# A change to a kernel

A Trainium2 kernel in raw Bass. Each change is traced through the code before it is run; then its result is given, and at the end why.

## The inputs

From the reference program:

~~~python
kernel_name = 'mk_flamingo_gated_d1_seqx_r8_f29c62'
~~~

The reference program's inputs, by name, type and shape:

~~~text
x: float32 [16, 128, 128]
ctx_1024: float32 [16, 77, 128]
g_xattn: float32 [1]
g_ffn: float32 [1]
L0_xattn_Wq: float32 [128, 128]
L0_xattn_Wkv: float32 [128, 256]
L0_xattn_Wproj: float32 [128, 128]
L0_xattn_q_gamma: float32 [8]
L0_xattn_k_gamma: float32 [8]
L0_ffn_Wg: float32 [128, 8]
L0_ffn_bg: float32 [8]
L0_ffn_W1: float32 [8, 128, 512]
L0_ffn_b1: float32 [8, 512]
L0_ffn_W3: float32 [8, 128, 512]
L0_ffn_b3: float32 [8, 512]
L0_ffn_W2: float32 [8, 512, 128]
L0_ffn_b2: float32 [8, 128]
~~~

## The kernel

This version passes the check below. Parts that the changes do not touch are left out, as marked.

~~~python
import concourse.bass as bass
from concourse import mybir
from concourse.alu_op_type import AluOpType as ALU
from contextlib import ExitStack
P = 128
NBATCH = 16
D = 128
HEADS = 16
HD = D // HEADS
KEYS = 77
FF = 512
EXPERTS = 8
CB = 4
CHUNKS = NBATCH // CB
CT = CB * P
FB = FF // P
UNITS = EXPERTS * FB
HG = 4
GROUPS = HEADS // HG
SLOT = 32
VW = HD + 1
VG = 8
VS = VG * VW
# ... lines 24 to 57 stand in the diff
def first_phase():
    return Phase(0, None, 0, ALONE)
# ... lines 60 to 63 left out
def build(nc, x, ctx_in, gx, gf, Wq, Wkv, Wproj, qg, kg, Wg, bg, W1, b1, W3, b3, W2, b2, consts, out):
    f32, f32r = mybir.dt.float32, mybir.dt.float32r
    i32, u32 = mybir.dt.int32, mybir.dt.uint32
    ACT, AX = mybir.ActivationFunctionType, mybir.AxisListType
    with ExitStack() as stack:
        def sb(name, shape, dt=f32):
            return stack.enter_context(nc.sbuf_tensor(name, shape, dt))
# ... lines 71 to 75 left out
        hmask = cst[:, P:P + HG]
# ... lines 77 to 80 left out
        sel = sb("sel", [SLOT, EXPERTS], f32r)
        acc = sb("acc", [P, CT])
# ... lines 83 to 87 left out
        wg = sb("wg", [D, 2, EXPERTS], f32r)
        EW = 3 * FF
        w_hi = sb("w_hi", [P, EXPERTS, EW], f32r)
        w_lo = sb("w_lo", [P, EXPERTS, EW], f32r)
        b1_sb, b3_sb = sb("b1_sb", [P, UNITS]), sb("b3_sb", [P, UNITS])
        bg_sb = sb("bg_sb", [P, EXPERTS])
        WR = 3 * EXPERTS
        b2_raw, b2_d = sb("b2_raw", [WR, D]), sb("b2_d", [WR, D])
        b2_hi, b2_s = sb("b2_hi", [WR, D], f32r), sb("b2_s", [WR, D], f32r)
# ... lines 97 to 102 left out
        pad, one = sb("pad", [P, 1]), sb("one", [P, 1])
        stats = sb("stats", [P, CB, 6])
# ... lines 105 to 111 stand in the diff
        NR = CB * HEADS
        ss = sb("ss", [P, 2 * NR])
        nt1, nt2, rinv = sb("nt1", [P, 2 * NR]), sb("nt2", [P, 2 * NR]), sb("rinv", [P, 2 * NR])
        qn, qhi = sb("qn", [P, CT]), sq.bitcast(f32r)
        kn, khi = sb("kn", [KEYS, CT]), on[0:KEYS, :, :].rearrange("p b d -> p (b d)").bitcast(f32r)
        q_st = sb("q_st", [P, CB, HEADS, SLOT])
        k_st = q_st[0:KEYS]
        qTh = sb("qTh", [D, CT], f32r)
# ... lines 120 to 125 stand in the diff
        oa = sb("oa", [VS, 2 * P])
        rden = sb("rden", [P, HEADS])
        oh, ol = xh, xl
        x2h, x2l = sb("x2h", [D, CT], f32r), sb("x2l", [D, CT], f32r)
        lg, ex, pr = sb("lg", [P, CB, EXPERTS]), sb("ex", [P, CB, EXPERTS]), sb("pr", [P, CB, EXPERTS])
        r4, s4 = sb("r4", [P, CB]), sb("s4", [P, CB])
        top = sb("top", [P, CB, 8])
# ... lines 133 to 136 left out
        c_st = sb("c_st", [P, CB, SLOT])
        cT = sb("cT", [SLOT, CT], f32r)
# ... lines 139 to 147 stand in the diff
        y = bank("y")
        score = [bank("score0"), bank("score1")]
        mix = bank("mix")
# ... lines 151 to 155 left out
        w_hi_done, w_lo_done = sem("w_hi_done"), sem("w_lo_done")
        init_done, tanh_done, b2_hi_done = sem("init_done"), sem("tanh_done"), sem("b2_hi_done")
        gk_done = sem("gk_done")
        link_s = sem("link_s")
        mix_full, mix_free = sem("mix_full"), sem("mix_free")
# ... lines 161 to 164 left out
        qn_done, kn_done, qhi_done, khi_done = sem("qn_done"), sem("kn_done"), sem("qhi_done"), sem("khi_done")
        qdup_done, kdup_done, klo_done = sem("qdup_done"), sem("kdup_done"), sem("klo_done")
        kbd_done, va_done = sem("kbd_done"), sem("va_done")
        pv_half = sem("pv_half")
        shift_done, on_done, oh_done, x1_done = sem("shift_done"), sem("on_done"), sem("oh_done"), sem("x1_done")
        xn2_done, x2h_done = sem("xn2_done"), sem("x2h_done")
        lg_done, ex_done, cst_done = sem("lg_done"), sem("ex_done"), sem("cst_done")
        up_full, gt_full = sem("up_full"), sem("gt_full")
        sil_done, h_done, hh_done, hl_done = sem("sil_done"), sem("h_done"), sem("hh_done"), sem("hl_done")
        y_part, y_free, acc_done, f_full = sem("y_part"), sem("y_free"), sem("acc_done"), sem("f_full")
        block = stack.enter_context(nc.Block())
        def mix_at(ph, name):
            return ph.base + (ph.order.index(name) + 1)
        def mix_before(ph, name):
            return ph.base + ph.order.index(name)
        def score_at(c, kind, b, g):
            return len(SCORE) * c + SCORE[(kind, b, g)] + 1
        def score_bank(kind, b, g):
# ... lines 183 to 188 stand in the diff
        def _(sp):
            sp.dma_start(cst[:, :], consts).then_inc(cst_in, 16)
            sp.dma_start(wq_raw[:, :], Wq).then_inc(small_in, 16)
            sp.dma_start(wkv_raw[:, :], Wkv).then_inc(small_in, 16)
# ... lines 193 to 213 left out
            def load(c):
# ... lines 215 to 221 stand in the diff
                sp.sem_inc(outb_free, 1)
# ... lines 223 to 230 left out
        def _(pool):
            def same(dst, src):
                ones = one[0:src.shape[0], :]
                while len(ones.shape) < len(src.shape):
                    ones = ones.unsqueeze(1)
                return nc.gpsimd.tensor_tensor(dst, src, ones.to_broadcast(list(src.shape)), ALU.mult)
            def split(e):
                pool.wait_ge(w_hi_done, e + 1)
                nc.gpsimd.tensor_tensor(w_lo[:, e, :], w_raw[:, e % 2, :], w_hi[:, e, :].bitcast(f32),
# ... lines 240 to 306 stand in the diff
            act.wait_ge(small_in, 64)
            nc.scalar.copy(wq[:, 0, :], wq_raw[:, :]).then_inc(small_hi, 1)
            nc.scalar.copy(wkv[:, 0, :], wkv_raw[:, :]).then_inc(small_hi, 1)
# ... lines 310 to 315 left out
            nc.scalar.copy(b2_hi[:, :], b2_raw[:, :]).then_inc(b2_hi_done, 1)
            def split(e):
                act.wait_ge(w_in[e % 2], 48 * (e // 2 + 1))
# ... lines 319 to 326 stand in the diff
                        k = score_bank("sc", b, j)
                        act.wait_ge(score_full, score_at(c, "sc", b, j))
                        if b >= 1 and j == 0:
                            act.wait_ge(pv_half, CB * c + b)
                        if b >= 1 and j == 2:
# ... lines 332 to 341 stand in the diff
                    nc.scalar.copy(xh[:, :], mix[:, :]).then_inc(xh_done, 1)
                elif n == "q":
                    nc.scalar.activation(sq[:, :], mix[:, :], ACT.Square).then_inc(qsq_done, 1)
# ... lines 345 to 360 left out
                elif n[:2] == "qS":
                    b = int(n[2:])
                    nc.scalar.copy(qsT[:, b % 2, :, :].rearrange("p i t -> p (i t)"),
                                   mix[:, :]).then_inc(mix_free, 1)
                elif n[:2] == "pv":
# ... lines 366 to 422 stand in the diff
            ve.memset(q_st[:, :, :, :], 0.0).then_inc(init_done, 1)
            ve.memset(c_st[:, :, :], 0.0).then_inc(init_done, 1)
            ve.memset(va[:, :, :, :], 0.0).then_inc(init_done, 1)
            dve.wait_ge(init_done, 3)
            for g in range(2):
# ... lines 428 to 433 stand in the diff
            dve.wait_ge(init_done, 4)
            ve.scalar_tensor_tensor(out=gk[:, :], in0=gk[:, :], scalar=float(HD) ** -0.5, in1=gq[:, :],
                                    op0=ALU.mult, op1=ALU.mult).then_inc(gk_done, 1)
# ... lines 437 to 443 left out
            for k, (raw, hi, lo) in enumerate([(wq_raw[:, :], wq[:, 0, :], wq[:, 1, :]),
# ... lines 445 to 448 left out
                ve.tensor_tensor(lo, raw, hi.bitcast(f32), ALU.subtract).then_inc(small_lo, 1)
            links = [0]
            def link(c, ins):
# ... lines 452 to 466 stand in the diff
                link(c, ve.tensor_scalar(t1.bitcast(i32), v.bitcast(i32), 1, None, ALU.logical_shift_right))
                link(c, ve.tensor_scalar(dst.bitcast(i32), t1.bitcast(i32), -1.0, float(MAGIC), ALU.mult, ALU.add))
# ... lines 469 to 491 left out
            def heads(ap):
                return ap.rearrange("p (h d) -> p h d", d=HD)
            ROOTS = (ss[:, :], rinv[:, :], nt1[:, :], nt2[:, :])
            def attn(ph, n):
# ... lines 496 to 505 left out
                elif n == "xT":
                    dve.wait_ge(xh_done, c + 1)
# ... lines 508 to 514 stand in the diff
                                     ALU.subtract).then_inc(mix_free, 1)
                elif n == "kv1":
# ... lines 517 to 530 stand in the diff
                                               rk[:, b * HEADS:(b + 1) * HEADS].unsqueeze(2)
                                               .to_broadcast([KEYS, HEADS, HD]), ALU.mult)
# ... lines 533 to 535 left out
                elif n == "qn":
                    ve.tensor_tensor(heads(qn[:, :]), heads(qr[:, :]),
                                     rinv[:, 0:NR].unsqueeze(2).to_broadcast([P, NR, HD]), ALU.mult).then_inc(qn_done, 1)
                    dve.wait_ge(kn_done, c + 1)
# ... lines 540 to 561 stand in the diff
                        ve.tensor_reduce(q_st[:, b, HG * g:HG * (g + 1), 3 * HD], src, AX.X, ALU.max,
# ... lines 563 to 578 left out
                elif n == "proj":
                    dve.wait_ge(mix_full, mix_at(ph, "proj"))
                    dve.wait_ge(tanh_done, 1)
                    ve.scalar_tensor_tensor(out=x1_chunk(c), in0=mix[:, :], scalar=gates[:, 0:1],
                                            in1=xc[:, :, :].rearrange("p b d -> p (b d)"),
# ... lines 584 to 596 stand in the diff
                                 ALU.add).then_inc(mix_free, 1)
                dve.wait_ge(mix_free, mix_at(ph, "gate"))
# ... lines 599 to 604 stand in the diff
                link(c, ve.tensor_tensor(pr[:, :, :], ex[:, :, :],
                                         r4[:, :].unsqueeze(2).to_broadcast([P, CB, EXPERTS]), ALU.mult))
                hold()
                for b in range(CB):
                    ins = ve.max(top[:, b, :], pr[:, b, :])
                link(c, ins)
                hold()
                for b in range(CB):
# ... lines 613 to 618 stand in the diff
                link(c, ve.tensor_tensor(top[:, :, 0:2], top[:, :, 0:2],
                                         r4[:, :].unsqueeze(2).to_broadcast([P, CB, 2]), ALU.mult))
                io = iota.unsqueeze(1).to_broadcast([P, CB, EXPERTS])
                for k, e in enumerate((e1, e2)):
                    link(c, ve.tensor_tensor(e[:, :, :], io, topf[:, :, k:k + 1].to_broadcast([P, CB, EXPERTS]),
                                             ALU.is_equal))
                    link(c, ve.tensor_tensor(e[:, :, :], e[:, :, :],
                                             top[:, :, k:k + 1].to_broadcast([P, CB, EXPERTS]), ALU.mult))
                link(c, ve.tensor_tensor(e1[:, :, :], e1[:, :, :], e2[:, :, :], ALU.add))
                link(c, ve.tensor_copy(chi[:, :, :], e1[:, :, :]))
                ve.tensor_copy(c_st[:, :, 0:EXPERTS], chi[:, :, :].bitcast(f32))
                ve.tensor_copy(c_st[:, :, 2 * EXPERTS:3 * EXPERTS], chi[:, :, :].bitcast(f32))
                ve.tensor_tensor(c_st[:, :, EXPERTS:2 * EXPERTS], e1[:, :, :], chi[:, :, :].bitcast(f32),
                                 ALU.subtract).then_inc(cst_done, 1)
            def weigh_y(ph, e):
                c = ph.ffn
                dve.wait_ge(y_part, UNITS * c + FB * (e + 1))
                dve.wait_ge(mix_free, mix_at(ph, f"w{e}"))
                if e == 0:
                    dve.wait_ge(outb_free, c + 1)
# ... lines 639 to 654 stand in the diff
                dve.wait_ge(f_full, c + 1)
# ... lines 656 to 678 stand in the diff
            pe.wait_ge(cst_in, 16)
            pe.wait_ge(small_hi, 5)
            pe.wait_ge(small_lo, 4)
            def three(dst, a_hi, a_lo, b_hi, b_lo, start=True, stop=True):
                nc.tensor.matmul(dst, a_hi, b_hi, start=start, stop=False)
                nc.tensor.matmul(dst, a_lo, b_hi, start=False, stop=False)
                return nc.tensor.matmul(dst, a_hi, b_lo, start=False, stop=stop)
            def turn(dst, src, n):
# ... lines 687 to 698 stand in the diff
                        k = score_bank(kind, b, g)
                        pe.wait_ge(score_free[k], score_before(c, kind, b, g))
# ... lines 701 to 728 left out
                elif n[:2] == "pv":
                    b = int(n[2:])
# ... lines 731 to 736 stand in the diff
                        last = turn(mix[:, b * P:(b + 1) * P], xn[:, b, :], P)
# ... lines 738 to 776 left out
                elif n[:2] == "oT":
                    for g in range(2):
                        last = turn(mix[:, g * VS:(g + 1) * VS], oa[:, g * P:(g + 1) * P], VS)
                elif n == "proj":
# ... lines 781 to 857 stand in the diff
    import concourse.bacc as bacc
# ... lines 859 to 861 left out
    sel = np.zeros((P, EXPERTS), np.float32)
    for e in range(EXPERTS):
        sel[e, e] = 1
        sel[e + EXPERTS, e] = 1
    consts = np.concatenate([
        np.eye(P, dtype=np.float32),
        (np.arange(P)[:, None] // HD % HG == np.arange(HG)[None, :]).astype(np.float32),
        np.tile(np.arange(EXPERTS, dtype=np.float32), (P, 1)),
        (np.arange(P)[:, None] < 2 * EXPERTS).astype(np.float32),
        (np.arange(P)[:, None] >= 2 * EXPERTS).astype(np.float32),
        sel], axis=1)
# ... lines 873 to 887 left out
~~~

## The check

Each version is built for the chip and then run in the instruction-level simulator with its race detector on. The run must end, and the outputs must be finite and agree with the reference within bounds. A version can fail by a data race, a semaphore race, a deadlock, NaN or inf, wrong values, a read of memory that it has not written, or a refusal by the build. The simulator fills memory that was never written with NaN and refuses most reads of bytes that still belong to an earlier tile.

## Change 1, to the kernel above

~~~diff
--- before.py
+++ after.py
@@ -24,34 +24,60 @@
 KVW = 2 * D
 LN_EPS, RMS_EPS, TOP_EPS = 1e-5, 1e-6, 1e-6
 MAGIC = 0x5F3759DF
-BESIDE = [
-    ["ln0"], ["ln1"], ["ln2", "xT"], ["q", "cT"], ["kv0"], ["kv1"], ["rs0"], ["rs1"],
-    ["rs2", "kn"], ["qn"], ["klo", "qT"], ["kT", "kS0"], ["kS1", "kS2"], ["kS3", "qlo"],
-    ["max0"], ["max1"], ["qS0", "sA0", "sB0"], ["qS1"],
-    ["sA1", "pv0", "sB1"], ["max2"], ["oT0", "qS2"],
-    ["sA2", "pv1", "sB2"], ["max3"], ["oT1", "qS3"],
-    ["sA3", "pv2", "sB3"], ["oT2"], ["pv3"], ["oT3"], ["oTT"], ["proj"], [], [],
-]
-STEPS = [n for names in BESIDE for n in names]
-ROUTE = ["x2T", "gate", "wT", "b2"]
-UNIT_GROUPS = {"max": range(4), "sA": range(0, 2), "sB": range(2, 4)}
-OWN = ["ln0", "ln1", "ln2", "rs0", "rs1", "rs2", "kn", "qn", "klo", "qlo"]
-def uses_mix(n):
-    return n not in OWN and n[:-1] not in UNIT_GROUPS
-ALONE = [n for n in STEPS if uses_mix(n)] + ROUTE
-BOTH = []
-for _t, _names in enumerate(BESIDE):
-    BOTH += [f"w{_t // FB}"] if _t % FB == 0 else []
-    BOTH += [n for n in _names if uses_mix(n)]
-BOTH += ROUTE
-LAST = [f"w{e}" for e in range(EXPERTS)]
+LAG = 3
+HB = LAG + 1
+PB = 3
+SCORES = (11.5, 14.5, 17.5, 20.5)
+AT = {
+    "cT": dict(pe=0.5, act=0.5, dve=0.6), "kv0": dict(pe=1.2, act=1.2), "kv1": dict(pe=2.0, act=2.0, dve=3.1),
+    "ln0": dict(dve=0.5), "ln1": dict(dve=1.0), "ln2": dict(dve=1.5),
+    "xT": dict(pe=2.8, act=3.0, dve=3.0), "q": dict(pe=4.0, act=4.0, dve=4.0),
+    "rs0": dict(dve=4.6), "rs1": dict(dve=5.0), "kn": dict(dve=5.6), "qn": dict(dve=6.0),
+    "qT": dict(pe=6.6, act=6.9), "kT": dict(pe=7.0, act=7.0),
+    "oTT": dict(pe=24.2, act=24.2, dve=24.2), "proj": dict(pe=25.0, dve=25.0),
+    "nrm": dict(dve=26.0), "ln3": dict(dve=27.0),
+    "x2T": dict(pe=28.2, act=28.2, dve=28.2), "gate": dict(pe=29.0, act=29.7, dve=29.0),
+    "top": dict(dve=30.2), "comb": dict(dve=30.6), "wT": dict(pe=31.8, act=31.8),
+}
+for _b in range(CB):
+    _u = SCORES[_b]
+    AT[f"klo{_b}"] = dict(dve=6.6 + 0.1 * _b)
+    AT[f"kS{_b}"] = dict(pe=7.6 + 0.6 * _b, act=7.7 + 0.6 * _b)
+    AT[f"qlo{_b}"] = dict(dve=_u - 1.7)
+    AT[f"mA{_b}"] = dict(pe=_u - 1.3, dve=_u - 1.2)
+    AT[f"mB{_b}"] = dict(pe=_u - 0.8, dve=_u - 0.8)
+    AT[f"qS{_b}"] = dict(pe=_u - 0.5, act=_u - 0.5)
+    AT[f"sA{_b}"] = dict(pe=_u, act=_u)
+    AT[f"sB{_b}"] = dict(pe=_u + 0.9, act=_u + 0.1)
+    AT[f"pv{_b}"] = dict(pe=_u + 2.0, act=_u + 2.1)
+    AT[f"oT{_b}"] = dict(pe=_u + 3.1, dve=_u + 3.1)
+    AT[f"kd{_b}"] = dict(pool=6.6 + 0.6 * _b)
+    AT[f"kb{_b}"] = dict(pool=(9.3, 12.0, 15.0, 18.0)[_b])
+    AT[f"va{_b}"] = dict(pool=_u + 0.2)
+    AT[f"qd{_b}"] = dict(pool=_u - 1.6)
+W_AT = (1.6, 5.6, 10.0, 12.6, 15.6, 18.6, 22.0, 26.6)
+SIDE = {f"w{_e}": dict(pe=_t, act=_t) for _e, _t in enumerate(W_AT)}
+SIDE["b2"] = dict(pe=2.6, act=2.6)
+ALL_MIX = ["cT", "kv0", "kv1", "xT", "q", "qT", "kT", "oTT", "proj", "x2T", "gate", "wT"] + \
+    [f"{n}{b}" for n in ("kS", "qS", "pv", "oT") for b in range(CB)]
+def steps_of(engine):
+    return sorted((t[engine], n) for n, t in AT.items() if engine in t)
+def due(ph, engine, slot, late):
+    first = slot + 0.5 * late
+    table = {**(AT if ph.attn is not None else {}), **(SIDE if ph.ffn is not None else {})}
+    return [n for t, n in sorted((t[engine], n) for n, t in table.items() if engine in t)
+            if first <= t + 1e-9 < first + 0.5]
+UNIT_GROUPS = {"mA": range(0, 2), "mB": range(2, 4), "sA": range(0, 2), "sB": range(2, 4)}
+ALONE = [n for _, n in steps_of("pe") if n in ALL_MIX]
+BOTH = [n for _, n in sorted((t["pe"], n) for n, t in {**AT, **SIDE}.items() if n in ALL_MIX or n in SIDE)]
+LAST = [n for _, n in sorted((t["pe"], n) for n, t in SIDE.items())]
 SCORE = {}
-for _n in STEPS:
+for _, _n in steps_of("pe"):
     for _g in UNIT_GROUPS.get(_n[:-1], ()):
-        SCORE[("max" if _n[:3] == "max" else "sc", int(_n[-1]), _g)] = len(SCORE)
+        SCORE[("max" if _n[0] == "m" else "sc", int(_n[-1]), _g)] = len(SCORE)
 NSCORE = len(SCORE) // 2
-SPLIT_AT = ["ln1", "xT", "cT", "kv1", "rs1", "qn", "kS1", "qlo"]
-NLINK = 66
+HIGH_AT = ["cT", "kv0", "kv1", "xT", "q", "kT", "kS1", "kS3"]
+NLINK = 67
 class Phase:
     def __init__(self, attn, ffn, base, order):
         self.attn, self.ffn, self.base, self.order = attn, ffn, base, order
@@ -105,7 +131,6 @@
         mv = sb("mv", [P, CB, 2])
         xn = sb("xn", [P, CB, D])
         xh, xl = sb("xh", [D, CT], f32r), sb("xl", [D, CT], f32r)
-        ch, cl = sb("ch", [D, CB * KEYS], f32r), sb("cl", [D, CB * KEYS], f32r)
         qr, sq = sb("qr", [P, CT]), xn[:, :, :].rearrange("p b d -> p (b d)")
         on = sb("on", [P, CB, D])
         kvr, ksq = sb("kvr", [KEYS, CB, KVW]), on[0:KEYS, :, :]
@@ -120,6 +145,7 @@
         kT = qr[:, 0:CB * KEYS]
         k_bd = sb("k_bd", [D, CB, HG, KEYS], f32r)
         ksT = sb("ksT", [P, CB, GROUPS, KEYS], f32r)
+        ch, cl = (ksT[:, b, :, :].rearrange("p i t -> p (i t)") for b in range(2))
         qsT = sb("qsT", [P, 2, GROUPS, P], f32r)
         probs = sb("probs", [KEYS, HG, GROUPS, P])
         va = sb("va", [KEYS, 1, 2, VG * (VS + VW)])
@@ -139,9 +165,10 @@
         cbc = sb("cbc", [P, 2, CT])
         arena = sb("arena", [P, 2 * EW])
         w_raw = arena[:, :].rearrange("p (k w) -> p k w", k=2)
-        sil, hf, yt = (arena[:, k * 2 * CT:(k + 1) * 2 * CT].rearrange("p (k t) -> p k t", k=2) for k in range(3))
+        hf = arena[:, 0:HB * CT].rearrange("p (k t) -> p k t", k=HB)
+        yt = arena[:, HB * CT:(HB + 2) * CT].rearrange("p (k t) -> p k t", k=2)
         outb = yt[:, 0, :]
-        hh, hl = sb("hh", [P, 2, CT], f32r), sb("hl", [P, 2, CT], f32r)
+        hh, hl = sb("hh", [P, PB, CT], f32r), sb("hl", [P, PB, CT], f32r)
         def bank(name):
             return stack.enter_context(nc.psum_tensor(name, [P, 512], f32))
         up, gt = [bank("up0"), bank("up1")], [bank("gt0"), bank("gt1")]
@@ -183,6 +210,10 @@
             return SCORE[(kind, b, g)] % 2
         def score_before(c, kind, b, g):
             return NSCORE * c + SCORE[(kind, b, g)] // 2
+        def y_reads(c, n):
+            return (EXPERTS + 1) * c + n + 1
+        def units(c, n):
+            return UNITS * c + n
         def x1_chunk(c):
             return x1[:, bass.ds((c % 2) * CT, CT)]
         @block.sync
@@ -215,7 +246,7 @@
                 sp.dma_start(xc[:, :, :], x[bass.ds(c * CB, CB), :, :].rearrange("b p d -> p b d")).then_inc(x_in, 16)
                 sp.dma_start(cc[:, :, :], ctx_in[bass.ds(c * CB, CB), :, :].rearrange("b p d -> p b d")).then_inc(c_in, 16)
             def store(c):
-                sp.wait_ge(y_free, (EXPERTS + 1) * c + EXPERTS + 1)
+                sp.wait_ge(y_free, y_reads(c, EXPERTS + 1))
                 sp.dma_start(out[bass.ds(c * CB, CB), :, :].rearrange("b p d -> p b d"),
                              outb.rearrange("p (b d) -> p b d", b=CB)).then_inc(out_done, 16)
                 sp.wait_ge(out_done, 16 * c + 16)
@@ -240,67 +271,75 @@
                                         ALU.subtract).then_inc(w_lo_done, 1)
             def heads(ap):
                 return ap.rearrange("p (h d) -> p h d", d=HD)
-            def values(ph, b):
-                for g in range(2):
-                    src = kvr[:, b, D:2 * D].rearrange("p (i g j d) -> p i g j d", i=GROUPS, g=2, d=HD)[:, :, g]
-                    dst = va[:, 0, g, :].rearrange("p (i j s) -> p i j s", i=GROUPS, j=2)[:, :, :, 0:HD]
-                    same(dst, src).then_inc(va_done, 1)
             def attn(ph, n):
-                c = ph.attn
-                if n == "klo":
+                c, b = ph.attn, int(n[-1])
+                if n[:2] == "kd":
                     pool.wait_ge(khi_done, c + 1)
-                    for b in range(CB):
-                        src = heads(khi[:, b * D:(b + 1) * D].bitcast(f32))
-                        same(k_st[:, b, :, 0:HD], src).then_inc(kdup_done, 1)
-                        same(k_st[:, b, :, HD:2 * HD], src).then_inc(kdup_done, 1)
-                elif n == "kT":
+                    src = heads(khi[:, b * D:(b + 1) * D].bitcast(f32))
+                    same(k_st[:, b, :, 0:HD], src).then_inc(kdup_done, 1)
+                    same(k_st[:, b, :, HD:2 * HD], src).then_inc(kdup_done, 1)
+                elif n[:2] == "kb":
                     pool.wait_ge(mix_free, mix_at(ph, "kT"))
-                    for b in range(CB):
-                        kb = kT[:, b * KEYS:(b + 1) * KEYS]
-                        nc.gpsimd.tensor_tensor(
-                            k_bd[:, b, :, :], kb.unsqueeze(1).to_broadcast([D, HG, KEYS]),
-                            hmask.unsqueeze(2).to_broadcast([D, HG, KEYS]), ALU.mult).then_inc(kbd_done, 1)
-                    values(ph, 0)
-                elif n == "qlo":
+                    nc.gpsimd.tensor_tensor(
+                        k_bd[:, b, :, :], kT[:, b * KEYS:(b + 1) * KEYS].unsqueeze(1).to_broadcast([D, HG, KEYS]),
+                        hmask.unsqueeze(2).to_broadcast([D, HG, KEYS]), ALU.mult).then_inc(kbd_done, 1)
+                elif n[:2] == "va":
+                    if b == 0:
+                        pool.wait_ge(mix_free, mix_at(ph, "kv1"))
+                    else:
+                        pool.wait_ge(mix_full, mix_at(ph, f"pv{b - 1}"))
+                    for g in range(2):
+                        src = kvr[:, b, D:2 * D].rearrange("p (i g j d) -> p i g j d", i=GROUPS, g=2, d=HD)[:, :, g]
+                        dst = va[:, 0, g, :].rearrange("p (i j s) -> p i j s", i=GROUPS, j=2)[:, :, :, 0:HD]
+                        same(dst, src).then_inc(va_done, 1)
+                elif n[:2] == "qd":
                     pool.wait_ge(mix_full, mix_at(ph, "kS3"))
-                    for b in range(CB):
-                        src = heads(qhi[:, b * D:(b + 1) * D].bitcast(f32))
-                        same(q_st[:, b, :, 0:HD], src).then_inc(qdup_done, 1)
-                        same(q_st[:, b, :, 2 * HD:3 * HD], src).then_inc(qdup_done, 1)
-                elif n[:2] == "pv" and n != f"pv{CB - 1}":
-                    pool.wait_ge(mix_full, mix_at(ph, n))
-                    values(ph, int(n[2:]) + 1)
-            def ffn(ph, t):
-                c, (e, f) = ph.ffn, divmod(t, FB)
-                pool.wait_ge(hh_done, UNITS * c + t + 1)
-                if t >= 2:
-                    pool.wait_ge(y_part, UNITS * c + t - 1)
-                nc.gpsimd.tensor_tensor(hl[:, t % 2, :], hf[:, t % 2, :], hh[:, t % 2, :].bitcast(f32),
+                    pool.wait_ge(qhi_done, c + 1)
+                    src = heads(qhi[:, b * D:(b + 1) * D].bitcast(f32))
+                    same(q_st[:, b, :, 0:HD], src).then_inc(qdup_done, 1)
+                    same(q_st[:, b, :, 2 * HD:3 * HD], src).then_inc(qdup_done, 1)
+            def low(c, t):
+                pool.wait_ge(hh_done, units(c, t + 1))
+                nc.gpsimd.tensor_tensor(hl[:, t % PB, :], hf[:, t % HB, :], hh[:, t % PB, :].bitcast(f32),
                                         ALU.subtract).then_inc(hl_done, 1)
-                if t >= FB and f == 2:
-                    add_y(ph, e - 1)
             def add_y(ph, e):
                 c = ph.ffn
-                pool.wait_ge(y_free, (EXPERTS + 1) * c + e + 1)
-                if e > 0:
+                pool.wait_ge(y_free, y_reads(c, e + 1))
+                if e == 0:
+                    pool.wait_ge(mix_free, mix_at(ph, "b2"))
+                else:
                     pool.wait_ge(acc_done, EXPERTS * c + e)
                 nc.gpsimd.tensor_tensor(acc[:, :], acc[:, :], yt[:, e % 2, :], ALU.add).then_inc(acc_done, 1)
+            def ffn(ph, s):
+                for late in (0, 1):
+                    if late:
+                        t = s + LAG - 1
+                        if t < UNITS:
+                            low(ph.ffn, t)
+                        elif ph.attn is not None:
+                            low(ph.attn, t - UNITS)
+                        if s % FB == 0 and s > 0:
+                            add_y(ph, s // FB - 1)
+                    for n in due(ph, "pool", s, late):
+                        attn(ph, n)
             pool.wait_ge(init_done, 4)
             ph = first_phase()
-            for n in STEPS:
+            for e in range(3):
+                split(e)
+            for k, (_, n) in enumerate(steps_of("pool")):
                 attn(ph, n)
-                if n in SPLIT_AT:
-                    split(SPLIT_AT.index(n))
+                if k < 5:
+                    split(3 + k)
+            for t in range(LAG - 1):
+                low(0, t)
             with pool.Fori(0, CHUNKS - 1) as i:
                 ph = middle_phase(i)
-                for t in range(UNITS):
-                    ffn(ph, t)
-                    for n in BESIDE[t]:
-                        attn(ph, n)
+                for s in range(UNITS):
+                    ffn(ph, s)
                 add_y(ph, EXPERTS - 1)
             ph = last_phase()
-            for t in range(UNITS):
-                ffn(ph, t)
+            for s in range(UNITS):
+                ffn(ph, s)
             add_y(ph, EXPERTS - 1)
         @block.scalar
         def _(act):
@@ -319,8 +358,6 @@
                 nc.scalar.copy(w_hi[:, e, :], w_raw[:, e % 2, :]).then_inc(w_hi_done, 1)
             def attn(ph, n):
                 c = ph.attn
-                if n in OWN or n[:3] == "max":
-                    return
                 if n[:2] in ("sA", "sB"):
                     b = int(n[2:])
                     for j in UNIT_GROUPS[n[:2]]:
@@ -332,10 +369,10 @@
                             act.wait_ge(mix_full, mix_at(ph, f"pv{b - 1}"))
                         nc.scalar.activation(probs[:, j, :, :].rearrange("p i t -> p (i t)"),
                                              score[k][0:KEYS, :], ACT.Exp).then_inc(score_free[k], 1)
-                    if n[:2] == "sB" and b >= 1:
-                        nc.scalar.copy(oa[:, :], mix[0:VS, 0:2 * P]).then_inc(mix_free, 1)
                     return
-                if n[:2] == "pv" and n != f"pv{CB - 1}":
+                if n == "gate":
+                    act.wait_ge(lg_done, c + 1)
+                    nc.scalar.activation(ex[:, :, :], lg[:, :, :], ACT.Exp).then_inc(ex_done, 1)
                     return
                 act.wait_ge(mix_full, mix_at(ph, n))
                 if n == "xT":
@@ -366,57 +403,61 @@
                     nc.scalar.copy(oa[:, :], mix[0:VS, 0:2 * P]).then_inc(mix_free, 1)
                 elif n == "oTT":
                     nc.scalar.copy(oh[:, :], mix[:, :]).then_inc(oh_done, 1)
-            def route(ph):
-                c = ph.attn
-                act.wait_ge(mix_full, mix_at(ph, "x2T"))
-                act.wait_ge(gt_full, UNITS * c)
-                nc.scalar.copy(x2h[:, :], mix[:, :]).then_inc(x2h_done, 1)
-                act.wait_ge(lg_done, c + 1)
-                nc.scalar.activation(ex[:, :, :], lg[:, :, :], ACT.Exp).then_inc(ex_done, 1)
-                act.wait_ge(mix_full, mix_at(ph, "wT"))
-                nc.scalar.copy(cT[:, :], mix[0:SLOT, :]).then_inc(mix_free, 1)
-                act.wait_ge(mix_full, mix_at(ph, "b2"))
-                act.wait_ge(f_full, c)
-                nc.scalar.copy(acc[:, :], mix[:, :]).then_inc(mix_free, 1)
-            def spread(ph, e):
-                act.wait_ge(mix_full, mix_at(ph, f"w{e}"))
+                elif n == "x2T":
+                    act.wait_ge(gt_full, UNITS * c)
+                    nc.scalar.copy(x2h[:, :], mix[:, :]).then_inc(x2h_done, 1)
+                elif n == "wT":
+                    nc.scalar.copy(cT[:, :], mix[0:SLOT, :]).then_inc(mix_free, 1)
+            def spread(ph, n):
+                act.wait_ge(mix_full, mix_at(ph, n))
+                if n == "b2":
+                    act.wait_ge(y_free, y_reads(ph.ffn, 0))
+                    nc.scalar.copy(acc[:, :], mix[:, :]).then_inc(mix_free, 1)
+                    return
+                e = int(n[1:])
                 if e >= 2:
-                    act.wait_ge(y_free, (EXPERTS + 1) * ph.ffn + e - 1)
+                    act.wait_ge(y_free, y_reads(ph.ffn, e - 1))
                 nc.scalar.copy(cbc[:, e % 2, :], mix[:, :]).then_inc(mix_free, 1)
-            def high(ph, t):
-                act.wait_ge(h_done, UNITS * ph.ffn + t + 1)
-                if t >= 2:
-                    act.wait_ge(y_part, UNITS * ph.ffn + t - 1)
-                nc.scalar.copy(hh[:, t % 2, :], hf[:, t % 2, :]).then_inc(hh_done, 1)
-            def ffn(ph, t):
-                c = ph.ffn
-                if t % FB == 0:
-                    spread(ph, t // FB)
-                act.wait_ge(up_full, UNITS * c + t + 1)
-                if t >= 2:
-                    act.wait_ge(h_done, UNITS * c + t - 1)
-                nc.scalar.activation(sil[:, t % 2, :], up[t % 2][:, :], ACT.Silu,
+            def silu(c, t, fresh=False):
+                act.wait_ge(up_full, units(c, t + 1))
+                if not fresh or t >= HB:
+                    act.wait_ge(hl_done, units(c, t + 1 - HB))
+                nc.scalar.activation(hf[:, t % HB, :], up[t % 2][:, :], ACT.Silu,
                                      bias=b1_sb[:, t:t + 1]).then_inc(sil_done, 1)
+            def high(c, t, fresh=False):
+                act.wait_ge(h_done, units(c, t + 1))
+                if t >= PB:
+                    act.wait_ge(y_part, units(c, t + 1 - PB))
+                elif t < 2 and not fresh:
+                    act.wait_ge(y_part, units(c, t - 1))
+                nc.scalar.copy(hh[:, t % PB, :], hf[:, t % HB, :]).then_inc(hh_done, 1)
+            def ffn(ph, s):
+                c, nxt = ph.ffn, ph.attn
+                for late in (0, 1):
+                    for part, t in ((high, s + LAG - 1),) if late else ((silu, s + LAG),):
+                        if t < UNITS:
+                            part(c, t)
+                        elif nxt is not None:
+                            part(nxt, t - UNITS)
+                    for n in due(ph, "act", s, late):
+                        (spread if n in SIDE else attn)(ph, n)
+            ph = first_phase()
+            for _, n in steps_of("act"):
+                attn(ph, n)
+                if n in HIGH_AT:
+                    split(HIGH_AT.index(n))
+            act.wait_ge(w_lo_done, EXPERTS)
+            for t in range(LAG):
+                silu(0, t, fresh=True)
                 if t >= 1:
-                    high(ph, t - 1)
-            ph = first_phase()
-            for n in STEPS:
-                attn(ph, n)
-                if n in SPLIT_AT:
-                    split(SPLIT_AT.index(n))
-            route(ph)
+                    high(0, t - 1, fresh=True)
             with act.Fori(0, CHUNKS - 1) as i:
                 ph = middle_phase(i)
-                for t in range(UNITS):
-                    ffn(ph, t)
-                    for n in BESIDE[t]:
-                        attn(ph, n)
-                high(ph, UNITS - 1)
-                route(ph)
+                for s in range(UNITS):
+                    ffn(ph, s)
             ph = last_phase()
-            for t in range(UNITS):
-                ffn(ph, t)
-            high(ph, UNITS - 1)
+            for s in range(UNITS):
+                ffn(ph, s)
         @block.vector
         def _(dve):
             ve = nc.vector
@@ -428,6 +469,7 @@
                 ve.memset(va[:, 0, g, :].rearrange("p (h s) -> p h s", h=VG)[:, :, HD:HD + 1], 1.0)
             ve.memset(one[:, :], 1.0)
             ve.memset(pad[:, :], 0.0).then_inc(outb_free, 1)
+            ve.memset(rden[:, :], 0.0).then_inc(y_free, 1)
             ve.memset(ss[:, :], 1.0).then_inc(init_done, 1)
             dve.wait_ge(bias_in, 160)
             dve.wait_ge(cst_in, 16)
@@ -452,15 +494,6 @@
                 links[0] += 1
                 ins.then_inc(link_s, 1)
                 dve.wait_ge(link_s, NLINK * c + links[0])
-            def inv_sqrt(c, v, dst, t1, t2):
-                link(c, ve.tensor_scalar(t1.bitcast(i32), v.bitcast(i32), 1, None, ALU.logical_shift_right))
-                link(c, ve.tensor_scalar(dst.bitcast(i32), t1.bitcast(i32), -1.0, float(MAGIC), ALU.mult, ALU.add))
-                link(c, ve.tensor_scalar(v, v, -0.5, None, ALU.mult))
-                for _ in range(3):
-                    link(c, ve.tensor_tensor(t1, dst, dst, ALU.mult))
-                    link(c, ve.tensor_tensor(t2, t1, v, ALU.mult))
-                    link(c, ve.scalar_tensor_tensor(out=dst, in0=t2, scalar=1.5, in1=dst,
-                                                    op0=ALU.add, op1=ALU.mult))
             def hold():
                 return ve.memset(pad[:, :], 0.0)
             def guess(c, v, dst, t1):
@@ -508,7 +541,8 @@
                     ve.tensor_tensor(xl[:, :], mix[:, :], xh[:, :].bitcast(f32), ALU.subtract).then_inc(mix_free, 1)
                 elif n == "q":
                     dve.wait_ge(qsq_done, c + 1)
-                    ve.tensor_reduce(ss[:, 0:NR], heads(sq[:, :]), AX.X, ALU.add)
+                    link(c, ve.tensor_reduce(ss[:, 0:NR], heads(sq[:, :]), AX.X, ALU.add))
+                    link(c, ve.tensor_scalar(ss[:, :], ss[:, :], 1.0 / HD, RMS_EPS, ALU.mult, ALU.add))
                 elif n == "cT":
                     dve.wait_ge(ch_done, c + 1)
                     ve.tensor_tensor(cl[:, :], mix[:, 0:CB * KEYS], ch[:, :].bitcast(f32),
@@ -517,14 +551,13 @@
                     dve.wait_ge(ksq_done, 2 * c + 2)
                     link(c, ve.tensor_reduce(ss[0:KEYS, NR:2 * NR],
                                              heads(ksq[:, :, :].rearrange("p b d -> p (b d)")), AX.X, ALU.add))
-                    link(c, ve.tensor_scalar(ss[:, :], ss[:, :], 1.0 / HD, RMS_EPS, ALU.mult, ALU.add))
                 elif n == "rs0":
                     guess(c, *ROOTS[0:3])
                     newton(c, *ROOTS, steps=1)
                 elif n == "rs1":
                     newton(c, *ROOTS, steps=2)
                 elif n == "kn":
-                    dve.wait_ge(mix_free, mix_at(ph, "kv1"))
+                    dve.wait_ge(mix_free, mix_at(ph, "q"))
                     rk = rinv[0:KEYS, NR:2 * NR]
                     for b in range(CB):
                         ins = ve.tensor_tensor(heads(kn[:, b * D:(b + 1) * D]), heads(kvr[:, b, 0:D]),
@@ -540,22 +573,21 @@
                     ve.tensor_copy(khi[:, :], kn[:, :]).then_inc(khi_done, 1)
                     dve.wait_ge(qn_done, c + 1)
                     ve.tensor_copy(qhi[:, :], qn[:, :]).then_inc(qhi_done, 1)
-                elif n == "klo":
+                elif n[:3] == "klo":
+                    b = int(n[3:])
                     dve.wait_ge(khi_done, c + 1)
-                    for b in range(CB):
-                        ve.tensor_tensor(k_st[:, b, :, 2 * HD:3 * HD], heads(kn[:, b * D:(b + 1) * D]),
-                                         heads(khi[:, b * D:(b + 1) * D].bitcast(f32)),
-                                         ALU.subtract).then_inc(klo_done, 1)
-                elif n == "qlo":
+                    ve.tensor_tensor(k_st[:, b, :, 2 * HD:3 * HD], heads(kn[:, b * D:(b + 1) * D]),
+                                     heads(khi[:, b * D:(b + 1) * D].bitcast(f32)),
+                                     ALU.subtract).then_inc(klo_done, 1)
+                elif n[:3] == "qlo":
+                    b = int(n[3:])
                     dve.wait_ge(qhi_done, c + 1)
                     dve.wait_ge(mix_full, mix_at(ph, "kS3"))
-                    for b in range(CB):
-                        ve.tensor_tensor(q_st[:, b, :, HD:2 * HD], heads(qn[:, b * D:(b + 1) * D]),
-                                         heads(qhi[:, b * D:(b + 1) * D].bitcast(f32)),
-                                         ALU.subtract)
-                elif n[:3] == "max":
-                    b = int(n[3:])
-                    for g in range(GROUPS):
+                    ve.tensor_tensor(q_st[:, b, :, HD:2 * HD], heads(qn[:, b * D:(b + 1) * D]),
+                                     heads(qhi[:, b * D:(b + 1) * D].bitcast(f32)), ALU.subtract)
+                elif n[:2] in ("mA", "mB"):
+                    b = int(n[2:])
+                    for g in UNIT_GROUPS[n[:2]]:
                         k = score_bank("max", b, g)
                         dve.wait_ge(score_full, score_at(c, "max", b, g))
                         src = score[k][:, 0:HG * KEYS].rearrange("p (h t) -> p h t", h=HG)
@@ -584,13 +616,27 @@
                                             op0=ALU.mult, op1=ALU.add).then_inc(mix_free, 1)
                     dve.wait_ge(mix_free, mix_at(ph, "proj"))
                     hold().then_inc(x1_done, 1)
+                elif n == "nrm":
                     moments(c, x1_chunk(c).rearrange("p (b d) -> p b d", b=CB))
+                elif n == "ln3":
                     newton(c, *NORM)
                     normed(x1_chunk(c).rearrange("p (b d) -> p b d", b=CB)).then_inc(xn2_done, 1)
-            def route(ph):
+                elif n in ("x2T", "gate", "top", "comb"):
+                    route(ph, n)
+            def route(ph, n):
                 c = ph.attn
-                dve.wait_ge(x2h_done, c + 1)
-                ve.tensor_tensor(x2l[:, :], mix[:, :], x2h[:, :].bitcast(f32), ALU.subtract).then_inc(mix_free, 1)
+                if n == "x2T":
+                    dve.wait_ge(x2h_done, c + 1)
+                    ve.tensor_tensor(x2l[:, :], mix[:, :], x2h[:, :].bitcast(f32),
+                                     ALU.subtract).then_inc(mix_free, 1)
+                elif n == "gate":
+                    logits(ph)
+                elif n == "top":
+                    top_two(ph)
+                else:
+                    combine(ph)
+            def logits(ph):
+                c = ph.attn
                 dve.wait_ge(mix_full, mix_at(ph, "gate"))
                 ve.tensor_tensor(lg[:, :, :], mix[:, 0:CB * EXPERTS].rearrange("p (b e) -> p b e", b=CB),
                                  bg_sb[:, :].unsqueeze(1).to_broadcast([P, CB, EXPERTS]),
@@ -599,6 +645,8 @@
                 link(c, ve.tensor_reduce(r4[:, :], lg[:, :, :], AX.X, ALU.max))
                 ve.tensor_tensor(lg[:, :, :], lg[:, :, :], r4[:, :].unsqueeze(2).to_broadcast([P, CB, EXPERTS]),
                                  ALU.subtract).then_inc(lg_done, 1)
+            def top_two(ph):
+                c = ph.attn
                 dve.wait_ge(ex_done, c + 1)
                 link(c, ve.tensor_reduce(s4[:, :], ex[:, :, :], AX.X, ALU.add))
                 link(c, ve.reciprocal(r4[:, :], s4[:, :]))
@@ -613,6 +661,8 @@
                     ins = ve.max_index(topi[:, b, :], top[:, b, :], pr[:, b, :])
                 link(c, ins)
                 link(c, ve.tensor_copy(topf[:, :, 0:2], topi[:, :, 0:2]))
+            def combine(ph):
+                c = ph.attn
                 link(c, ve.tensor_tensor(s4[:, :], top[:, :, 0], top[:, :, 1], ALU.add))
                 link(c, ve.tensor_scalar(s4[:, :], s4[:, :], TOP_EPS, None, ALU.add))
                 link(c, ve.reciprocal(r4[:, :], s4[:, :]))
@@ -639,16 +689,21 @@
                 if e >= 2:
                     dve.wait_ge(acc_done, EXPERTS * c + e - 1)
                 ve.tensor_tensor(yt[:, e % 2, :], y[:, :], cbc[:, e % 2, :], ALU.mult).then_inc(y_free, 1)
-            def ffn(ph, t):
-                c, (e, f) = ph.ffn, divmod(t, FB)
-                dve.wait_ge(gt_full, UNITS * c + t + 1)
-                dve.wait_ge(sil_done, UNITS * c + t + 1)
-                if t >= 2:
-                    dve.wait_ge(hl_done, UNITS * c + t - 1)
-                ve.scalar_tensor_tensor(out=hf[:, t % 2, :], in0=gt[t % 2][:, :], scalar=b3_sb[:, t:t + 1],
-                                        in1=sil[:, t % 2, :], op0=ALU.add, op1=ALU.mult).then_inc(h_done, 1)
-                if t >= FB and f == 2:
-                    weigh_y(ph, e - 1)
+            def hidden(c, t):
+                dve.wait_ge(gt_full, units(c, t + 1))
+                dve.wait_ge(sil_done, units(c, t + 1))
+                ve.scalar_tensor_tensor(out=hf[:, t % HB, :], in0=gt[t % 2][:, :], scalar=b3_sb[:, t:t + 1],
+                                        in1=hf[:, t % HB, :], op0=ALU.add, op1=ALU.mult).then_inc(h_done, 1)
+            def ffn(ph, s):
+                if s + LAG < UNITS:
+                    hidden(ph.ffn, s + LAG)
+                elif ph.attn is not None:
+                    hidden(ph.attn, s + LAG - UNITS)
+                for late in (0, 1):
+                    if late and s % FB == FB - 1 and s < UNITS - 1:
+                        weigh_y(ph, s // FB)
+                    for n in due(ph, "dve", s, late):
+                        attn(ph, n)
             def finish(ph):
                 c = ph.ffn
                 weigh_y(ph, EXPERTS - 1)
@@ -656,23 +711,21 @@
                 ve.scalar_tensor_tensor(out=outb, in0=y[:, :], scalar=gates[:, 1:2], in1=x1_chunk(c),
                                         op0=ALU.mult, op1=ALU.add).then_inc(y_free, 1)
             ph = first_phase()
-            for n in STEPS:
+            for _, n in steps_of("dve"):
                 attn(ph, n)
-            route(ph)
             assert links[0] == NLINK, links[0]
+            for t in range(LAG):
+                hidden(0, t)
             with dve.Fori(0, CHUNKS - 1) as i:
                 ph = middle_phase(i)
                 links[0] = 0
-                for t in range(UNITS):
-                    ffn(ph, t)
-                    for n in BESIDE[t]:
-                        attn(ph, n)
+                for s in range(UNITS):
+                    ffn(ph, s)
                 finish(ph)
-                route(ph)
             assert links[0] == NLINK, links[0]
             ph = last_phase()
-            for t in range(UNITS):
-                ffn(ph, t)
+            for s in range(UNITS):
+                ffn(ph, s)
             finish(ph)
         @block.tensor
         def _(pe):
@@ -687,12 +740,10 @@
                 return nc.tensor.transpose(dst, src, ident[0:n, 0:n])
             def attn(ph, n):
                 c = ph.attn
-                if n in OWN:
-                    return
                 if n[:-1] in UNIT_GROUPS:
-                    kind, b = "max" if n[:3] == "max" else "sc", int(n[-1])
-                    if kind == "max" and b == 0:
-                        pe.wait_ge(kbd_done, CB * c + CB)
+                    kind, b = "max" if n[0] == "m" else "sc", int(n[-1])
+                    if kind == "max":
+                        pe.wait_ge(kbd_done, CB * c + b + 1)
                     if n[:2] == "sA":
                         pe.wait_ge(mix_free, mix_at(ph, f"qS{b}"))
                     for g in UNIT_GROUPS[n[:-1]]:
@@ -731,6 +782,10 @@
                     for g in (2, 3):
                         pe.wait_ge(score_free[score_bank("sc", b, g)], score_before(c, "sc", b, g) + 1)
                     pe.wait_ge(va_done, 2 * CB * c + 2 * (b + 1))
+                elif n == "x2T":
+                    pe.wait_ge(xn2_done, c + 1)
+                elif n == "wT":
+                    pe.wait_ge(cst_done, c + 1)
                 pe.wait_ge(mix_free, mix_before(ph, n))
                 if n == "xT":
                     for b in range(CB):
@@ -781,77 +836,75 @@
                     for b in range(CB):
                         s = slice(b * P, (b + 1) * P)
                         last = three(mix[:, s], oh[:, s], ol[:, s], wp[:, 0, :], wp[:, 1, :])
+                elif n == "x2T":
+                    for b in range(CB):
+                        last = turn(mix[:, b * P:(b + 1) * P], xn[:, b, :], P)
+                elif n == "gate":
+                    for b in range(CB):
+                        s = slice(b * P, (b + 1) * P)
+                        last = three(mix[:, b * EXPERTS:(b + 1) * EXPERTS], x2h[:, s], x2l[:, s],
+                                     wg[:, 0, :], wg[:, 1, :])
+                elif n == "wT":
+                    for b in range(CB):
+                        last = turn(mix[0:SLOT, b * P:(b + 1) * P], c_st[:, b, :], P)
                 last.then_inc(mix_full, 1)
-            def route(ph):
-                c = ph.attn
-                for n in ROUTE:
-                    if n == "x2T":
-                        pe.wait_ge(xn2_done, c + 1)
-                    elif n == "wT":
-                        pe.wait_ge(cst_done, c + 1)
-                    elif n == "b2":
-                        pe.wait_ge(gk_done, 4)
-                    pe.wait_ge(mix_free, mix_before(ph, n))
-                    if n == "x2T":
-                        for b in range(CB):
-                            last = turn(mix[:, b * P:(b + 1) * P], xn[:, b, :], P)
-                    elif n == "gate":
-                        for b in range(CB):
-                            s = slice(b * P, (b + 1) * P)
-                            last = three(mix[:, b * EXPERTS:(b + 1) * EXPERTS], x2h[:, s], x2l[:, s],
-                                         wg[:, 0, :], wg[:, 1, :])
-                    elif n == "wT":
-                        for b in range(CB):
-                            last = turn(mix[0:SLOT, b * P:(b + 1) * P], c_st[:, b, :], P)
-                    if n == "b2":
-                        last = nc.tensor.matmul(mix[:, :], b2_s[:, :], cT[0:WR, :], start=True, stop=True)
-                    last.then_inc(mix_full, 1)
-            LAG = 2
+            def side(ph, n):
+                pe.wait_ge(mix_free, mix_before(ph, n))
+                if n == "b2":
+                    pe.wait_ge(gk_done, 4)
+                    ins = nc.tensor.matmul(mix[:, :], b2_s[:, :], cT[0:WR, :], start=True, stop=True)
+                else:
+                    e = int(n[1:])
+                    ins = nc.tensor.matmul(mix[:, :], sel[0:16, e:e + 1].to_broadcast([16, P]), cT[0:16, :],
+                                           start=True, stop=True)
+                ins.then_inc(mix_full, 1)
+            def hidden(c, t, fresh=False):
+                e, f = divmod(t, FB)
+                for k, (bank_, full, free) in enumerate([(up[t % 2], up_full, sil_done),
+                                                         (gt[t % 2], gt_full, h_done)]):
+                    if not fresh or t >= 2:
+                        pe.wait_ge(free, units(c, t - 1))
+                    s = slice(k * FF + f * P, k * FF + (f + 1) * P)
+                    three(bank_[:, :], w_hi[:, e, s], w_lo[:, e, s], x2h[:, :], x2l[:, :]).then_inc(full, 1)
             def down(ph, t):
                 c, (e, f) = ph.ffn, divmod(t, FB)
-                pe.wait_ge(hl_done, UNITS * c + t + 1)
-                if f == 0 and e > 0:
-                    pe.wait_ge(y_free, (EXPERTS + 1) * c + e)
+                pe.wait_ge(hl_done, units(c, t + 1))
+                if f == 0:
+                    pe.wait_ge(y_free, y_reads(c, e))
                 s = slice(2 * FF + f * P, 2 * FF + (f + 1) * P)
-                three(y[:, :], w_hi[:, e, s], w_lo[:, e, s], hh[:, t % 2, :], hl[:, t % 2, :],
+                three(y[:, :], w_hi[:, e, s], w_lo[:, e, s], hh[:, t % PB, :], hl[:, t % PB, :],
                       start=(f == 0), stop=(f == FB - 1)).then_inc(y_part, 1)
-            def ffn(ph, t):
-                c, (e, f) = ph.ffn, divmod(t, FB)
-                if f == 0:
-                    pe.wait_ge(mix_free, mix_before(ph, f"w{e}"))
-                    nc.tensor.matmul(mix[:, :], sel[0:16, e:e + 1].to_broadcast([16, P]), cT[0:16, :],
-                                     start=True, stop=True).then_inc(mix_full, 1)
-                for k, (bank_, full, free) in enumerate([(up[t % 2], up_full, sil_done),
-                                                         (gt[t % 2], gt_full, h_done)]):
-                    if t >= 2:
-                        pe.wait_ge(free, UNITS * c + t - 1)
-                    s = slice(k * FF + f * P, k * FF + (f + 1) * P)
-                    three(bank_[:, :], w_hi[:, e, s], w_lo[:, e, s], x2h[:, :], x2l[:, :]).then_inc(full, 1)
-                if t >= LAG:
-                    down(ph, t - LAG)
+            def ffn(ph, s):
+                if s + LAG < UNITS:
+                    hidden(ph.ffn, s + LAG)
+                elif ph.attn is not None:
+                    if s + LAG == UNITS:
+                        pe.wait_ge(mix_free, mix_at(ph, "x2T"))
+                    hidden(ph.attn, s + LAG - UNITS)
+                for late in (0, 1):
+                    if late:
+                        down(ph, s)
+                    for n in due(ph, "pe", s, late):
+                        (side if n in SIDE else attn)(ph, n)
             def finish(ph):
-                for t in range(UNITS - LAG, UNITS):
-                    down(ph, t)
                 pe.wait_ge(acc_done, EXPERTS * ph.ffn + EXPERTS)
                 for b in range(CB):
                     last = turn(y[:, b * P:(b + 1) * P], acc[:, b * P:(b + 1) * P], P)
                 last.then_inc(f_full, 1)
             ph = first_phase()
-            for n in STEPS:
+            for _, n in steps_of("pe"):
                 attn(ph, n)
-            route(ph)
             pe.wait_ge(w_lo_done, EXPERTS)
+            for t in range(LAG):
+                hidden(0, t, fresh=True)
             with pe.Fori(0, CHUNKS - 1) as i:
                 ph = middle_phase(i)
-                for t in range(UNITS):
-                    ffn(ph, t)
-                    for n in BESIDE[t]:
-                        attn(ph, n)
+                for s in range(UNITS):
+                    ffn(ph, s)
                 finish(ph)
-                route(ph)
             ph = last_phase()
-            for t in range(UNITS):
-                ffn(ph, t)
+            for s in range(UNITS):
+                ffn(ph, s)
             finish(ph)
 def kernel(**inputs):
     import numpy as np
~~~

### Trace

1. Hunks in order.
 - The schedule becomes `AT`/`SIDE` times with LAG=3, HB=4, PB=3 and NLINK=67.
 - `ch, cl` become views of `ksT[:, 0]` and `ksT[:, 1]`.
 - `hf` has four slots and `yt` two in `arena`; `sil` goes; `hh`, `hl` have three slots.
 - `y_reads` and `units` are added, and the store wait uses `y_reads`.
 - Pool steps become per batch, with new `low`, changed waits in `add_y`, and new split places.
 - ACT gets `silu`, `high`, and `b2` in `spread`.
 - DVE gets an extra `y_free` increment, per-batch `klo`/`qlo`, `mA`/`mB`, and a split route.
 - PE gets `side`, `hidden`, `down`, and chunk c+1's first three units inside chunk c.

2. Shapes. `arena` holds 2*1536 = 3072 elements; `hf` takes 0:2048 and `yt` 2048:3072, exactly full. `ksT[:, b]` is 4*77 = 308 elements, equal to CB*KEYS. All operands stay SBUF or the same PSUM banks, and Pool touches no PSUM.

3. Can `w_raw` still be live when `hf` is written? ACT has `act.wait_ge(w_lo_done, EXPERTS)` before `silu(0, 0)`. The first `yt` write follows `y_part`, and PE also waited on `w_lo_done`. Closed.

4. `ch`/`cl` lifetime. `cT` writes them at 0.5 and 0.6; PE `kv0`, `kv1` read them at 1.2 and 2.0; ACT `kS0`, `kS1` overwrite at 7.7 and 8.3 after `mix_full`. The Trainium skill (TensorE page) states that matmuls start and complete in program order, so the `mix_full` of kS0 covers kv1. In the other direction, ACT `cT` waits for a `mix_full` issued after the earlier chunk's sB3, the last `ksT` reader. Closed.

5. Mix order for BOTH: cT, kv0, w0, kv1, b2, xT, q, w1, qT, kT, kS0..kS3, w2, qS0, w3, pv0, qS1, oT0, w4, pv1, qS2, oT1, w5, pv2, qS3, oT2, w6, pv3, oT3, oTT, proj, w7, x2T, gate, wT. PE issues by half slots from the same times, so issue matches index. ACT and DVE visit their own entries in the same relative order. `kn` now waits on q; q follows kv1 here, so both `qr` and `kvr` are covered.

6. `hf` ring. `silu(t)` waits `hl_done` for t-3, meaning low(t-4). For t=0 of chunk c: 32c-3, so low(28), the last user of slot 0. Chunk 0, t=3 in the loop waits 0. DVE writes `hf` in place over `in1`, with exact overlap, and `h_done` gates `high`; `hh_done` gates `low`. Closed.

7. `hh` ring does not divide 32, so the seam needs numbers. Units 29, 30, 31 use slots 2, 0, 1. New t=0 (slot 0) waits 32c-1, so down(30). t=1 waits 32c, down(31). t=2 has no wait of its own, but ACT already passed 32c, which covers down(29). t=3 waits 32c+1, down(0). `hl` inherits this through `hh_done`. Closed.

8. up/gt banks at the seam: t=0 waits 32c-1, so silu and hidden 30; t=1 waits 32c; the fresh t=2 waits 1. Right.

9. Does x2h change under unit 31? PE issues hidden(31) at the start of slot 28; ACT x2T waits `gt_full` 32c with c = ph.attn, which is all units of the chunk before. PE then waits `mix_free` of x2T before the new unit 0 in slot 29. Closed.

10. `y_free`: one initial increment, then nine per chunk, so n reads of chunk c give 9c+n+1. Store waits 9c+10, the finish. Down(0) waits 9c+1. b2 waits 9c+1 before overwriting `acc`, after PE has turned the old `acc` into y and DVE has read it. w1 follows b2 on ACT, so `cbc[1]` is safe from the earlier weigh_y(7). `cbc[0]` at w0 needs weigh_y(6) at slot 27; ACT passed `lg_done` from DVE slot 29. w7 waits 9c+7, weigh_y(5). Add_y(0) waits for b2. Closed.

11. Deadlock at half slots. ACT reaches sB1 at 14.6 while PE issues it at 15.4. In between PE does oT0 (needs qS1's free, given at 14.0) and hidden(18) (needs silu 16 and DVE hidden 16). It has passed down(14) (low 14, slot 12). None needs the blocked ACT. DVE weigh_y(4) in slot 19 follows mA3 at 19.3, and PE issues mA3 before down(19). Finish: weigh_y(7), add_y(7), PE turn, f_full; no cycle.

12. Start-up splits. Pool does split 0..2, needing ACT after cT, kv0, kv1. Then kd0, 3, kd1, 4, kd2, 5, kd3, 6, kb0, 7. Split(5) needs ACT after kT, which needs no kd; split(6) needs kS1, after kd3 at the latest; split(7) needs kS3. The raw pair frees in time: high 5 needs low 3, after kd0. No cycle.

13. Per-batch Pool work: kb_b gives `kbd_done` 4c+b+1 and max b waits exactly that. kb3 at 18.0 still reads `kT` in `qr`; next written by q of the next chunk, after max3. va_b waits for pv(b-1); va0 waits on kv1's free, later than the old pv3. qd_b waits kS3 and `qhi_done`.

14. Link count: q gains a linked reduce, and kv1 loses its tensor_scalar to q, so 66+1 = 67. DVE runs kv1 (3.1) before q (4.0), so the scaling sees both halves of `ss`.

15. Score indices: mA0, mB0, sA0, sB0, mA1 and so on alternate two banks, and each PE use waits `score_before`. Splitting max into halves makes any statement after the group loop run twice per batch. The lines that signal the shift to qS are left out, so this stays undecided.

16. Space. `hh`, `hl` grow 4096 bytes; `ch`, `cl` return 2464; net 1632 bytes. The printed tensors come to about 193 KiB. Left-out tensors (`wq`, `wp`, `wkv`, `xc`, `cc`, `x1`) may bring it close to the roughly 208 KiB the Trainium skill (SBUF page) gives for trn2. The total cannot be formed, so some risk of a refusal remains.

17. Weighing: every printed ring, alias and count closes. The riskiest new access is `high` writing `hh[0]` for the next chunk during slot 30, closed by `act.wait_ge(y_part, units(c, t - 1))`. Remaining doubts are the unprinted shift signal and the space. The forecast is a pass.

Verdict before the run: it passes the check (chance of passing: 72 in 100).

### Result

The version passed the check.

## Why change 1 passed

A near version failed with a data race:

~~~text
RaceCondition: Single-core race (core 0)
READ(qr) without proper synchronization with prior op WRITE(qr) which is Activation instruction #19, but this READ is only synchronized with Activation instructions through #18.
Prior Instruction I-601 : ACT TensorCopy out=[dt.float32@qr_set:[[512, 128], [1, 512]]] in=[dt.float32@mix_set:[[512, 128], [1, 512]]]  update:S[mix_free]++1
Current Instruction I-1529 : DVE TensorTensor out=[dt.float32@qn_set:[[512, 128], [1, 512]]] in=[dt.float32@qr_set:[[512, 128], [1, 512]], dt.float32@rinv_set:[[128, 128], [1, 64], [0, 8]]] op=AluOpType.mult  update:S[qn_done]++1
~~~

From that version to this one (the hunks that bear on the fault; 6 others are left out):

~~~diff
--- before.py
+++ after.py
@@ -567,5 +558,5 @@
                     newton(c, *ROOTS, steps=2)
                 elif n == "kn":
-                    dve.wait_ge(mix_free, mix_at(ph, "kv1"))
+                    dve.wait_ge(mix_free, mix_at(ph, "q"))
                     rk = rinv[0:KEYS, NR:2 * NR]
                     for b in range(CB):
~~~

The easiest place to break was the DVE read of `qr` in `qn`. In the old kernel `"q"` precedes `kv1` in the `mix` order, so `dve.wait_ge(mix_free, mix_at(ph, "kv1"))` in `kn` also covered the ACT copy into `qr`. Change 1 puts `kv1` at pe=2.0 and `q` at pe=4.0. The wait is now `mix_at(ph, "q")`, and DVE runs `kn` (5.6) before `qn` (6.0).

PE waits on `mix_before` ahead of each `mix` use, so the count for `q` cannot be reached before the `qr` copy increments `mix_free`. It also implies `kv1`, which protects `kvr`.

The near version kept the `kv1` wait. Its message names that gap: I-601 copies `mix` to `qr` and increments `mix_free`, while I-1529 reads `qr` and `rinv` into `qn`, synchronized with Activation only through #18, one short of #19. #18 is likely the Square whose `qsq_done` DVE awaits in `q`; its instruction is not printed. The 6 other differing hunks are not printed; they are described only as not bearing on the fault.

The deciding rule comes from the message and the code: a reader on another engine must be synchronized with the write itself; a wait for the increment of an earlier instruction of the writing engine does not cover it.

On a chip. No chip run of this version is shown, and a pass in the simulator leaves that open.

The trace in hindsight. The forecast was right. Step 5 decided it: "`kn` now waits on q; q follows kv1 here".

One false phrase, also in step 5: "ACT and DVE visit their own entries in the same relative order". DVE takes `xT` at 3.0 and `kv1` at 3.1, while the `mix` order has `kv1` first. It is harmless, because DVE's `kv1` step waits on `ksq_done` and does not read `mix`.

The other counts recount correctly, including 67 links, the `y_free` values, the seam slots 2, 0, 1, and the net 1632 bytes.

Step 15 rested on left-out lines and step 16 on an incomplete total. The pass settles both for the check: the shift signalling works and the allocation fits.

To carry over. When a reschedule reorders the users of one shared counter, recheck every wait that covered a second buffer only because its writer came earlier in the old order. Here that was `qr` behind the `kv1` wait.
